# A change to a kernel

A Trainium2 kernel in Tile for eight cores. Each change is traced through the code before it is run; then its result is given, and at the end why.

## The inputs

From the reference program:

~~~python
kernel_name = 'mk_conv_seq_d4_conv_nchw16_8d143f'
~~~

The reference program's inputs, by name, type and shape, before any split over the cores:

~~~text
x: bfloat16 [8, 16, 512, 512]
L0_conv_w1: bfloat16 [16, 16, 3, 3]
L0_conv_b1: bfloat16 [16]
L0_conv_w2: bfloat16 [16, 16, 3, 3]
L0_conv_b2: bfloat16 [16]
L1_conv_w1: bfloat16 [16, 16, 3, 3]
L1_conv_b1: bfloat16 [16]
L1_conv_w2: bfloat16 [16, 16, 3, 3]
L1_conv_b2: bfloat16 [16]
L3_conv_w1: bfloat16 [16, 16, 3, 3]
L3_conv_b1: bfloat16 [16]
L3_conv_w2: bfloat16 [16, 16, 3, 3]
L3_conv_b2: bfloat16 [16]
~~~

## The kernel

This version passes the check below.

~~~python
import numpy as np
import ml_dtypes
import concourse.bass as bass
import concourse.tile as tile
from concourse import mybir
from concourse.libnrt import (
    PhysicalAddress,
    get_dma_mask_from_physical,
    logical_to_physical_core_id,
)
BF = mybir.dt.bfloat16
F32 = mybir.dt.float32
I32 = mybir.dt.int32
ALU = mybir.AluOpType
ACTF = mybir.ActivationFunctionType
AX = mybir.AxisListType
CONVS = ["L0_conv_w1", "L0_conv_w2", "L1_conv_w1", "L1_conv_w2", "L3_conv_w1", "L3_conv_w2"]
BIASES = ["L0_conv_b1", "L0_conv_b2", "L1_conv_b1", "L1_conv_b2", "L3_conv_b1", "L3_conv_b2"]
MAGIC = float(1.5 * 2**23)
def input_shard_spec():
    return {}
def const_tables():
    p = np.arange(128)
    m = np.arange(128)
    cb = np.zeros((128, 648), np.float32)
    cb[:, 0:128] = np.eye(128)
    cb[:, 128:256] = -np.eye(128)
    cb[:96, 256:384] = (p[:96, None] % 16 == m[None, :] % 16)
    cb[:96, 384:390] = (p[:96, None] // 16 == np.arange(6)[None, :])
    cb[:, 392:520] = (p[:, None] // 16 == m[None, :] // 16) & (p[:, None] % 16 == 0)
    cb[:, 520:648] = (p[:, None] // 16 == m[None, :] // 16) & (p[:, None] % 16 == 1)
    cf = np.zeros((128, 128 + 64 + 2), np.float32)
    cf[:, 0:128] = np.eye(128)
    sc = np.arange(64)
    cf[:, 128:192] = (p[:, None] % 16 == sc[None, :] % 16) & (p[:, None] // 32 == sc[None, :] // 16)
    cf[:, 192] = ((p >> 4) & 1) == 0
    cf[:, 193] = ((p >> 4) & 1) == 1
    em = np.ones((8, 128, 12), np.float32)
    q = p >> 5
    r = (p >> 4) & 1
    for c in range(8):
        mt = float(c != 0)
        mb = float(c != 7)
        hm1 = np.where(r == 0, mt, 1.0)
        h31 = np.where(r == 0, 1.0, mb)
        em[c, :, 0] = np.where(q == 0, mt, 1.0)
        em[c, :, 1] = np.where(q == 0, hm1, 1.0)
        em[c, :, 2] = np.where(q == 3, h31, 1.0)
        em[c, :, 3] = np.where(q == 3, mb, 1.0)
        em[c, :, 4] = np.where(q == 2, h31, 1.0)
        em[c, :, 5] = hm1
        em[c, :, 6] = h31
        em[c, :, 7] = mt
        em[c, :, 8] = mb
        em[c, :, 9] = np.where(q == 0, mt, 1.0)
        em[c, :, 10] = np.where(q == 3, mb, 1.0)
        em[c, :, 11] = np.where(q == 0, mt, np.where(q == 3, mb, 1.0))
    return cb.astype(ml_dtypes.bfloat16), cf, em
TA, TB, TC, TD, TE, HM1, H31, MTOP, MBOT, NTOP, NBOT, NTB = range(12)
IDX = {0: 0, 3: 1, 1: 2, 2: 3}
FILL = 20
class Ctx:
    pass
def load_weights(K, ins):
    nc, V, T = K.nc, K.nc.vector, K.nc.tensor
    with K.tc.sbuf_pool(name="pw", bufs=1) as PW:
        w_all = PW.tile([96, 144], BF, name="w_all")
        b_all = PW.tile([96, 1], BF, name="b_all")
        for i in range(6):
            nc.scalar.dma_start(out=w_all[16 * i:16 * i + 16, :], in_=ins[CONVS[i]][:, :, :, :].rearrange("o i a b -> o (i a b)"))
        for i in range(6):
            nc.gpsimd.dma_start(out=b_all[16 * i:16 * i + 16, :], in_=ins[BIASES[i]][:].unsqueeze(1))
        cb, cf = K.cb, K.cf
        wv = w_all[:].rearrange("p (ci t) -> p ci t", t=9)
        wrep = PW.tile([96, 9, 8, 16], BF, name="wrep")
        for rep in range(8):
            V.tensor_copy(wrep[:, :, rep, :], wv.rearrange("p ci t -> p t ci"))
        wt = K.PS.tile([128, 2, 512], F32, name="ps")
        TT = PW.tile([128, 3, 6, 3, 16], F32, name="TT")
        for tap in range(9):
            T.matmul(wt[:, tap // 5, (tap % 5) * 96:(tap % 5) * 96 + 96],
                     lhsT=wrep[:, tap].rearrange("p r c -> p (r c)"), rhs=cb[0:96, 0:96], start=True, stop=True)
        for tap in range(9):
            V.tensor_copy(TT[:, tap // 3, :, tap % 3, :], wt[:, tap // 5, (tap % 5) * 96:(tap % 5) * 96 + 96].rearrange("p (c o) -> p c o", o=16))
        def m(ap):
            return ap.rearrange("p c k o -> p (c k) o")
        W32 = K.W32
        Tk = [m(TT[:, ky]) for ky in range(3)]
        m0, m1 = cf[:, 192:193], cf[:, 193:194]
        tmp = PW.tile([128, 18, 16], F32, name="tmp")
        V.tensor_scalar(tmp[:], Tk[0], m0, None, op0=ALU.mult)
        V.scalar_tensor_tensor(m(W32[:, 0, :, :, 0:16]), Tk[1], m1, tmp[:], op0=ALU.mult, op1=ALU.add)
        V.tensor_scalar(m(W32[:, 0, :, :, 16:32]), Tk[0], m1, None, op0=ALU.mult)
        V.tensor_scalar(m(W32[:, 1, :, :, 0:16]), Tk[2], m0, None, op0=ALU.mult)
        tmp2 = PW.tile([128, 18, 16], F32, name="tmp2")
        V.tensor_scalar(tmp2[:], Tk[1], m0, None, op0=ALU.mult)
        V.scalar_tensor_tensor(m(W32[:, 1, :, :, 16:32]), Tk[2], m1, tmp2[:], op0=ALU.mult, op1=ALU.add)
        bd = PW.tile([96, 6], BF, name="bd")
        V.tensor_scalar(bd[:], cb[0:96, 384:390], b_all[:], None, op0=ALU.mult)
        bt = K.PS.tile([128, 2, 512], F32, name="ps")
        T.matmul(bt[:, 0, 0:6], lhsT=cb[0:96, 256:384], rhs=bd[:], start=True, stop=True)
        V.tensor_copy(K.bv[:], bt[:, 0, 0:6])
def masked_biases(K):
    for l in range(3):
        K.nc.vector.tensor_scalar(K.bm[:, l, :], K.em[:, 0:9], K.bv[:, 2 * l:2 * l + 1], None, op0=ALU.mult)
def conv_mm(K, wl, rows, cols, src, bank):
    for ab in range(2):
        for dx in range(3):
            for t in rows:
                for q in cols:
                    a = src(t, q, ab, dx)
                    if a is None:
                        continue
                    K.nc.tensor.matmul(bank(t)[32 * q:32 * q + 32, :], lhsT=K.W32[32 * t:32 * t + 32, ab, wl, dx, :], rhs=a,
                                       start=(ab == 0 and dx == 0), stop=(ab == 1 and dx == 2), tile_position=(32 * t, 32 * q))
def evac_h(K, l, H, ps2, masks, np_, rows):
    A = K.nc.scalar
    def ev(i0, n, ps, k0, mk):
        o, i = H[0:np_, i0:i0 + n, 1:513], ps[0:np_, k0:k0 + n, :]
        if mk is None:
            A.activation(o, i, ACTF.Relu, bias=K.bv[0:np_, 2 * l:2 * l + 1])
        else:
            A.activation(o, i, ACTF.Relu, bias=K.bm[0:np_, l, mk:mk + 1], scale=K.em[0:np_, mk:mk + 1])
    m0, m3 = masks
    if m0 is None and m3 is None and 3 in rows:
        ev(0, 2, ps2[0], 0, None)
    else:
        ev(0, 1, ps2[0], 0, m0)
        if 3 in rows:
            ev(1, 1, ps2[0], 1, m3)
    if 1 in rows:
        K.alt += 1
        if K.alt % 2 or K.light:
            ev(2, 2, ps2[1], 0, None)
        else:
            K.nc.vector.tensor_scalar(H[0:np_, 2:4, 1:513], ps2[1][0:np_], K.bv[0:np_, 2 * l:2 * l + 1], 0.0, op0=ALU.add, op1=ALU.max)
def evac_res(K, l, pst, n, a, dst, resid, add):
    b2 = K.bv[:, 2 * l + 1:2 * l + 2]
    if a == 0 and not K.light:
        K.nc.vector.scalar_tensor_tensor(dst, pst[0][:, 0:n, :], b2, resid, op0=ALU.add, op1=ALU.add)
    else:
        t = K.RT.tile([128, 2, 512], BF, name="rt")
        K.nc.scalar.activation(t[:, 0:n], pst[a][:, 0:n, :], ACTF.Identity, bias=b2)
        (K.nc.gpsimd if K.light else K.nc.vector).tensor_tensor(dst, t[:, 0:n], resid, op=ALU.add)
def hbank(ps2):
    return lambda s: ps2[IDX[s] // 2][:, IDX[s] % 2, :]
def mm_h(K, wl, rows, cols, src):
    n = 2 if 1 in rows else 1
    ps2 = [K.PS.tile([128, 2, 512], F32, name="ps") for _ in range(n)]
    conv_mm(K, wl, rows, cols, src, hbank(ps2))
    return ps2
B0 = {0: (-3, 3, 4, 3), 1: (-2, 3, 4, 3), 2: (-1, 2, 3, 2)}
B0M = {
    0: {0: (TA, None), 1: (TA, TC), 2: (TB, TD), 3: (None, TD)},
    1: {0: (TA, TC), 1: (TB, TD), 2: (None, None), 3: (None, TE)},
    2: {0: (TB, None), 1: (None, None), 2: (None, TC)},
}
def b0_load(K, idx):
    N0 = K.N0
    for s in range(4):
        lo, hi = (0 if s == 0 else -3), (8 if s == 3 else 11)
        for r in range(2):
            d = N0[32 * s + 16 * r:32 * s + 16 * r + 16]
            K.ldq().dma_start(out=d[:, lo + 3:hi + 3, 1:513], in_=K.xg[r, :, bass.ds(32 * idx + 8 * s + lo, hi - lo), 0, :])
            if s == 0:
                K.ldq().dma_start(out=d[:, 0:3, 1:513], in_=K.xg[r, :, bass.ds((32 * idx + 253) % 256, 3), 0, :])
            if s == 3:
                K.ldq().dma_start(out=d[:, 11:14, 1:513], in_=K.xg[r, :, bass.ds((32 * idx + 32) % 256, 3), 0, :])
def mul(K, ap, col):
    K.nc.vector.tensor_scalar(ap, ap, K.em[0:ap.shape[0], col:col + 1], None, op0=ALU.mult)
def b0_layer(K, l, woff, resid, dst):
    base, step, nv, nu = B0[l]
    Hs = K.H0
    w0 = woff
    def c1(v):
        def src(s, j, ab, dx):
            p = base + step * j + v + ab
            if l == 1 and j == 3 and v >= 2:
                return None
            o = K.n0base(p) + w0 + dx
            return K.N0f[32 * s:32 * s + 32, o:o + 512]
        ps2 = mm_h(K, 2 * l, range(4), range(4), src)
        evac_h(K, l, Hs[v], ps2, B0M[l][v], 96 if (l == 1 and v >= 2) else 128, range(4))
    def c2(u):
        nj = 3 if (l == 1 and u >= 1) else 4
        pst = [K.PS.tile([128, 2, 512], F32, name="ps") for _ in range(2)]
        conv_mm(K, 2 * l + 1, range(nj), range(4),
                lambda j, s, ab, dx: Hs[u + ab][32 * j:32 * j + 32, IDX[s], dx:dx + 512],
                lambda j: pst[j // 2][:, j % 2, :])
        for a in range(2):
            n = min(2, nj - 2 * a)
            evac_res(K, l, pst, n, a, dst(2 * a, n, u), resid(2 * a, n, u), K.nc.vector)
    for v in range(nv):
        c1(v)
        yield "c1"
    for u in range(nu):
        c2(u)
        yield "c2"
def b0_pre(K):
    N0 = K.N0
    mul(K, N0[:, 0:3, 1:513], NTOP)
    mul(K, N0[:, 11:14, 1:513], NBOT)
    def view(l):
        base, step, nv, nu = B0[l]
        def f(j0, n, u):
            i = base + 1 + 3 + u + step * j0
            return N0[:, i:i + step * (n - 1) + 1:step, 1:513]
        return f
    yield from b0_layer(K, 0, 0, view(0), view(0))
    mul(K, N0[:, 1:3, 1:513], NTOP)
    mul(K, N0[:, 11:13, 1:513], NBOT)
    yield from b0_layer(K, 1, 0, view(1), view(1))
def xc_psum(K, m, h):
    ps = K.PL.tile([128, 2, 512], F32, name=K.pln)
    for i in range(2):
        n = K.N0[:, 3 + 4 * m + 2 * h + i]
        K.nc.tensor.matmul(ps[:, i, :], lhsT=K.cb[:, 0:128], rhs=n[:, 1:513], start=True, stop=False)
        K.nc.tensor.matmul(ps[:, i, :], lhsT=K.cb[:, 128:256], rhs=n[:, 0:512], start=False, stop=True)
    return ps
def gmax_to_all(K, col, out):
    V, T = K.nc.vector, K.nc.tensor
    mt = K.PL.tile([128, 2, 512], F32, name=K.pln)
    T.matmul(mt[0:1, 0, 0:128], lhsT=col, rhs=K.cf[:, 0:128], start=True, stop=True)
    g1 = K.P0.tile([1, 1], F32, name=f"g1_{K.uid()}")
    V.tensor_reduce(g1[:], mt[0:1, 0, 0:128], axis=AX.X, op=ALU.max)
    if out is not None:
        bcast(K, g1, out)
    return g1
def bcast(K, g1, out):
    mb = K.PL.tile([128, 2, 512], F32, name=K.pln)
    K.nc.tensor.matmul(mb[:, 0, 0:1], lhsT=K.ones[:], rhs=g1[:], start=True, stop=True)
    K.nc.vector.tensor_copy(out, mb[:, 0, 0:1])
def lsb_consts(K, g, q5):
    V = K.nc.vector
    V.tensor_scalar(q5[:, 0:1], g, float(np.sqrt(2.0)), None, op0=ALU.mult)
    V.tensor_scalar(q5[:, 1:2].bitcast(I32), q5[:, 0:1].bitcast(I32), 0x7F800000, None, op0=ALU.bitwise_and)
    V.tensor_scalar(q5[:, 2:3], q5[:, 1:2], 2.0**-6, None, op0=ALU.mult)
    V.reciprocal(q5[:, 3:4], q5[:, 2:3])
    V.tensor_scalar(q5[:, 3:4], q5[:, 3:4], 1.2, None, op0=ALU.mult)
    V.tensor_scalar(q5[:, 3:4].bitcast(I32), q5[:, 3:4].bitcast(I32), 0x7F800000, None, op0=ALU.bitwise_and)
    V.tensor_scalar(q5[:, 4:5], q5[:, 3:4], q5[:, 3:4], 10.0, op0=ALU.mult, op1=ALU.mult)
    V.tensor_tensor(q5[:, 5:6], q5[:, 2:3], q5[:, 2:3], op=ALU.mult)
def l2(K, L2, q5, gm, known=None):
    nc = K.nc
    V, A, G, T = nc.vector, nc.scalar, nc.gpsimd, nc.tensor
    lsb, inv, thr, l2q = q5[:, 2:3], q5[:, 3:4], q5[:, 4:5], q5[:, 5:6]
    MM = range(2)
    t1, t2, k, k1b, k2b, U = L2.t1, L2.t2, L2.k, L2.k1b, L2.k2b, L2.U
    def fl(a):
        return a.rearrange("p u w -> p (u w)")
    def v8(a):
        return a.rearrange("p u (b w) -> p u b w", w=8)
    def red(eng, o, a):
        eng.tensor_reduce(o, a.rearrange("p u (b w) -> p b u w", w=8), axis=AX.XY, op=ALU.add)
    for m in MM:
        for h in range(2):
            xc = xc_psum(K, m, h)
            A.activation(t1[m][:, 2 * h:2 * h + 2], xc[:], ACTF.Copy)
    if known is None:
        V.tensor_reduce(gm[:, 0:1], fl(t1[0][:]), axis=AX.X, op=ALU.max, apply_absolute_value=True)
        gmax_to_all(K, gm[:, 0:1], L2.gall[:])
        lsb_consts(K, L2.gall[:], q5)
    else:
        lsb_consts(K, known, q5)
    for m in MM:
        V.tensor_scalar(t2[m][:], t1[m][:], inv, MAGIC, op0=ALU.mult, op1=ALU.add)
        V.tensor_scalar(k[:, m], t2[m][:], MAGIC, None, op0=ALU.subtract)
        for ch, kb in ((1, k2b), (0, k1b)):
            for h in range(2):
                pk = K.PL.tile([128, 2, 512], F32, name=K.pln)
                for i in range(2):
                    T.matmul(pk[:, i, :], lhsT=K.cb[:, 392 + 128 * ch:520 + 128 * ch], rhs=k[:, m, 2 * h + i, :], start=True, stop=True)
                A.activation(kb[:, m, 2 * h:2 * h + 2, :], pk[:], ACTF.Copy)
    if known is None:
        V.tensor_reduce(gm[:, 1:2], fl(t1[1][:]), axis=AX.X, op=ALU.max, apply_absolute_value=True)
    for m in MM:
        G.tensor_tensor(t2[m][:], k[:, m], k2b[:, m], op=ALU.mult)
    red(V, U[:, 0, 0], k[:, 0])
    red(V, U[:, 0, 1], k[:, 1])
    for m in MM:
        V.tensor_tensor(t1[m][:], k[:, m], k1b[:, m], op=ALU.mult)
        red(V, U[:, 1, m], t1[m][:])
    for m in MM:
        red(V, U[:, 2, m], t2[m][:])
    sp = K.PL.tile([128, 2, 512], F32, name=K.pln)
    for u in range(3):
        T.matmul(sp[:, 0, 64 * u:64 * u + 64], lhsT=U[:, u].rearrange("p m b -> p (m b)"), rhs=K.cf[:, 128:192], start=True, stop=True)
    Sg = L2.Sg
    V.tensor_copy(Sg[:].rearrange("p u s c -> p (u s c)"), sp[:, 0, 0:192])
    S0, S1, S2 = Sg[:, 0], Sg[:, 1], Sg[:, 2]
    A1, A2, A11, A12, A22 = S0[:, :, 0], S0[:, :, 1], S1[:, :, 0], S2[:, :, 0], S2[:, :, 1]
    cnt = [0]
    def new():
        cnt[0] += 1
        return L2.sc[:, cnt[0] - 1, :]
    def tt(a, b, op, o=None):
        o = new() if o is None else o
        V.tensor_tensor(o, a, b, op=op)
        return o
    def cen(a, x1, x2):
        mm = tt(x1, x2, ALU.mult)
        V.scalar_tensor_tensor(mm, a, 64.0, mm, op0=ALU.mult, op1=ALU.subtract)
        return mm
    def bc(a):
        return a.unsqueeze(2).to_broadcast([128, 4, 16])
    pq = L2.pq
    c1, c2_, u1, u2, u3, u4 = (b[:] for b in L2.bg)
    tt(S0, bc(A1), ALU.mult, u1)
    tt(S0, bc(A2), ALU.mult, u2)
    C11, C12, C22 = cen(A11, A1, A1), cen(A12, A1, A2), cen(A22, A2, A2)
    V.scalar_tensor_tensor(c1, S1, 64.0, u1, op0=ALU.mult, op1=ALU.subtract)
    V.scalar_tensor_tensor(c2_, S2, 64.0, u2, op0=ALU.mult, op1=ALU.subtract)
    Dt = tt(C11, C22, ALU.mult)
    d2 = tt(C12, C12, ALU.mult)
    tt(c1, bc(C22), ALU.mult, u1)
    tt(c2_, bc(C12), ALU.mult, u2)
    tt(Dt, d2, ALU.subtract, Dt)
    tt(c2_, bc(C11), ALU.mult, u3)
    tt(c1, bc(C12), ALU.mult, u4)
    z = new()
    V.tensor_scalar(z, Dt, 0.0, None, op0=ALU.is_equal)
    tt(u1, u2, ALU.subtract, u1)
    tt(Dt, z, ALU.add, Dt)
    tt(u3, u4, ALU.subtract, u3)
    rec = new()
    V.reciprocal(rec, Dt)
    zi = new()
    V.tensor_scalar(zi, z, -1.0, 1.0, op0=ALU.mult, op1=ALU.add)
    zl = new()
    V.tensor_scalar(zl, z, l2q, None, op0=ALU.mult)
    tt(rec, zi, ALU.mult, rec)
    tt(S1, bc(zl), ALU.mult, u2)
    tt(S2, bc(zl), ALU.mult, u4)
    tt(u1, bc(rec), ALU.mult, u1)
    tt(u3, bc(rec), ALU.mult, u3)
    tt(u1, u2, ALU.add, pq[:, 0])
    tt(u3, u4, ALU.add, pq[:, 1])
    def rep(i, src):
        V.tensor_copy(L2.rep[i][:], src.unsqueeze(2).to_broadcast([128, 4, 2, 16]))
    def back(idx, dst, pt, exp=1):
        for i in idx:
            T.matmul(pt[:, 0, 128 * i:128 * i + 128], lhsT=L2.rep[i][:].rearrange("p s r c -> p (s r c)"), rhs=K.cf[:, 0:128], start=True, stop=True)
    rep(0, pq[:, 0])
    rep(1, pq[:, 1])
    pt = K.PL.tile([128, 2, 512], F32, name=K.pln)
    back((0, 1), None, pt)
    A.activation(L2.P[:, 0:2].rearrange("p a b -> p (a b)"), pt[:, 0, 0:256], ACTF.Copy)
    tt(pq[:, 0], bc(A1), ALU.mult, u1)
    tt(pq[:, 1], bc(A2), ALU.mult, u2)
    V.tensor_scalar(zi, zi, 1.0 / 64.0, None, op0=ALU.mult)
    tt(u1, u2, ALU.add, u1)
    tt(S0, bc(z), ALU.mult, u2)
    tt(S0, u1, ALU.subtract, u1)
    tt(u1, bc(zi), ALU.mult, u1)
    tt(u1, u2, ALU.add, pq[:, 2])
    rep(2, pq[:, 2])
    pt = K.PL.tile([128, 2, 512], F32, name=K.pln)
    back((2,), None, pt)
    A.activation(L2.P[:, 2], pt[:, 0, 256:384], ACTF.Copy)
    def b8(i, m):
        return L2.P[:, i, 64 * m:64 * m + 64].unsqueeze(1).unsqueeze(3).to_broadcast([128, 4, 64, 8])
    for m in MM:
        G.tensor_tensor(v8(t2[m][:]), v8(k2b[:, m]), b8(1, m), op=ALU.mult)
    for m in MM:
        V.tensor_tensor(v8(t1[m][:]), v8(k1b[:, m]), b8(0, m), op=ALU.mult)
    nf, f2 = new(), new()
    V.tensor_scalar(nf, C11, 0.0, None, op0=ALU.not_equal)
    V.tensor_scalar(f2, C22, 0.0, None, op0=ALU.not_equal)
    tt(nf, f2, ALU.max, nf)
    for m in MM:
        V.tensor_tensor(v8(t1[m][:]), v8(t1[m][:]), b8(2, m), op=ALU.add)
    for m in MM:
        V.tensor_tensor(t1[m][:], t1[m][:], t2[m][:], op=ALU.add)
        A.activation(fl(t1[m][:]), fl(t1[m][:]), ACTF.Identity, bias=K.magic[:])
        A.activation(fl(k2b[:, m]), fl(t1[m][:]), ACTF.Identity, bias=K.nmagic[:])
        V.tensor_tensor(k1b[:, m], k2b[:, m], k[:, m], op=ALU.subtract)
        A.activation(fl(t2[m][:]), fl(k1b[:, m]), ACTF.Square)
    for m in MM:
        red(V, U[:, 0, m], t2[m][:])
    lp = K.PL.tile([128, 2, 512], F32, name=K.pln)
    T.matmul(lp[:, 0, 0:64], lhsT=U[:, 0].rearrange("p m b -> p (m b)"), rhs=K.cf[:, 128:192], start=True, stop=True)
    V.tensor_scalar(u1.rearrange("p s c -> p (s c)"), lp[:, 0, 0:64], thr, None, op0=ALU.is_le)
    tt(u1, bc(nf), ALU.mult, u1)
    V.tensor_copy(L2.repb[:], u1.unsqueeze(2).to_broadcast([128, 4, 2, 16]))
    mk = k2b
    for m in MM:
        pt = K.PL.tile([128, 2, 512], F32, name=K.pln)
        T.matmul(pt[:, 0, :], lhsT=L2.repb[64 * m:64 * m + 64].rearrange("p s r c -> p (s r c)"),
                 rhs=K.cb[64 * m:64 * m + 64, 64 * m:64 * m + 64].unsqueeze(2).to_broadcast([64, 64, 8]), start=True, stop=True)
        A.activation(mk[:, m, 0, :], pt[:, 0, :], ACTF.Copy)
        V.tensor_tensor(k1b[:, m], k1b[:, m], mk[:, m, 0, :].unsqueeze(1).to_broadcast([128, 4, 512]), op=ALU.mult)
        V.tensor_tensor(k[:, m], k[:, m], k1b[:, m], op=ALU.add)
        V.tensor_scalar(K.rr[:, 1 + 4 * m:5 + 4 * m, :], k[:, m], lsb, None, op0=ALU.mult)
def l2_tiles(pool):
    L = Ctx()
    L.t1 = [pool.tile([128, 4, 512], F32, name=f"t1{m}") for m in range(2)]
    L.t2 = [pool.tile([128, 4, 512], F32, name=f"t2{m}") for m in range(2)]
    L.k = pool.tile([128, 2, 4, 512], BF, name="k")
    L.k1b = pool.tile([128, 2, 4, 512], BF, name="k1b")
    L.k2b = pool.tile([128, 2, 4, 512], BF, name="k2b")
    L.gall = pool.tile([128, 1], F32, name="gall")
    L.repb = pool.tile([128, 4, 2, 16], BF, name="repb")
    for nm, sh in (("U", [128, 3, 2, 64]), ("Sg", [128, 3, 4, 16]), ("sc", [128, 14, 4]), ("pq", [128, 3, 4, 16]), ("P", [128, 3, 128])):
        setattr(L, nm, pool.tile(sh, F32, name=nm))
    L.bg = [pool.tile([128, 4, 16], F32, name=f"bg{i}") for i in range(6)]
    L.rep = [pool.tile([128, 4, 2, 16], F32, name=f"rep{i}") for i in range(3)]
    return L
def run(gen, n=None):
    k = 0
    for _ in gen:
        k += 1
        if n is not None and k >= n:
            return True
    return False
def b0_x3(K):
    V = K.nc.vector
    for a, b in ((3, 7), (7, 11), (2, 3), (11, 12)):
        n = K.N0[:, a:b, 0:512]
        V.tensor_tensor(n, n, K.rr[:, a - 2:b - 2, :], op=ALU.add)
    K.nc.vector.memset(K.N0[:, 2:12, 512:513], 0.0)
    mul(K, K.N0[:, 2:3, 0:512], NTOP)
    mul(K, K.N0[:, 11:12, 0:512], NBOT)
def b0_l3(K):
    def resid(j0, n, u):
        i = 3 + 2 * j0 + u
        return K.N0[:, i:i + 2 * (n - 1) + 1:2, 0:512]
    def dst(j0, n, u):
        i = 2 * j0 + u
        return K.O0[:, i:i + 2 * (n - 1) + 1:2, :]
    yield from b0_layer(K, 2, -1, resid, dst)
def group(tile_, b0, J):
    g = Ctx()
    g.b0, g.J, g.late = b0, J, b0 > 1
    n = 2 + 12 * J * 514
    g.Nf = tile_[:, 0:n]
    g.N = tile_[:, 2:n].rearrange("p (a j w) -> p a j w", j=J, w=514)
    g.base = lambda p, j: 2 + (p * J + j) * 514
    return g
def clear_pads(E, g):
    E.memset(g.Nf[:, 0:2], 0.0)
    E.memset(g.N[:, :, :, 0:1], 0.0)
    E.memset(g.N[:, :, :, 513:514], 0.0)
    E.memset(g.N[32:64, 9:12, :, 1:513], 0.0)
    E.memset(g.N[64:96, 9:12, :, 1:513], 0.0)
def clear_n0(K):
    V = K.nc.vector
    V.memset(K.N0f[:, 0:2], 0.0)
    V.memset(K.N0[:, :, 0:1], 0.0)
    V.memset(K.N0[:, :, 513:514], 0.0)
def load_masks(K, idx):
    K.nc.sync.dma_start(out=K.em[:], in_=K.em_d[bass.ds(idx, 1), :].rearrange("a (p f) -> (a p) f", p=128))
def verdict(K, mm, g8, q5, q5t, flag):
    V = K.nc.vector
    V.tensor_reduce(mm[:, 0:1], g8[:, :, 0], axis=AX.X, op=ALU.max)
    V.tensor_reduce(mm[:, 1:2], g8[:, :, 1], axis=AX.X, op=ALU.min)
    V.tensor_reduce(mm[:, 2:3], g8[:, :, 1], axis=AX.X, op=ALU.max)
    bcast(K, mm[:, 0:1], K.gtrue[:])
    lsb_consts(K, K.gtrue[:], q5t)
    V.tensor_tensor(mm[:, 1:2], mm[:, 1:2], q5t[0:1, 2:3], op=ALU.not_equal)
    V.tensor_tensor(mm[:, 2:3], mm[:, 2:3], q5t[0:1, 2:3], op=ALU.not_equal)
    V.tensor_tensor(mm[:, 1:2], mm[:, 1:2], mm[:, 2:3], op=ALU.max)
    V.tensor_copy(flag, mm[:, 1:2])
def recompute(K, out, rrd, q5t, gm):
    tc, V, S = K.tc, K.nc.vector, K.nc.sync
    outk = out.rearrange("b ch (k s u r) w -> k s r ch u b w", k=8, s=4, r=2)
    def b0(idx):
        clear_n0(K)
        load_masks(K, idx)
        masked_biases(K)
        b0_load(K, idx)
        run(b0_pre(K))
    with tc.sbuf_pool(name="f2", bufs=1) as F2:
        L2 = l2_tiles(F2)
        with tc.For_i(0, 8, 1) as idx:
            b0(idx)
            l2(K, L2, q5t, gm, known=K.gtrue[:])
            for s in range(4):
                S.dma_start(out=rrd[bass.ds(32 * idx + 8 * s, 8)].rearrange("n p w -> p n w"), in_=K.rr[32 * s:32 * s + 32, 1:9, :])
    with tc.sbuf_pool(name="f3", bufs=1) as F3:
        K.O0 = F3.tile([128, 8, 512], BF, name="O0f")
        def put(idx, u, O, b0_, J):
            for s in range(4):
                for r in range(2):
                    S.dma_start(out=outk[bass.ds(idx, 1), s, r, :, u, b0_:b0_ + J, :].rearrange("a c b w -> (a c) b w"), in_=O[32 * s + 16 * r:32 * s + 16 * r + 16])
        with tc.For_i(0, 8, 1) as idx:
            b0(idx)
            for s in range(4):
                lo, hi = (0 if s == 0 else -1), (8 if s == 3 else 9)
                q = slice(32 * s, 32 * s + 32)
                S.dma_start(out=K.rr[q, 1 + lo:1 + hi, :], in_=rrd[bass.ds(32 * idx + 8 * s + lo, hi - lo)].rearrange("n p w -> p n w"))
                if s == 0:
                    S.dma_start(out=K.rr[q, 0, :], in_=rrd[bass.ds((32 * idx + 255) % 256, 1)].rearrange("n p w -> (n p) w"))
                if s == 3:
                    S.dma_start(out=K.rr[q, 9, :], in_=rrd[bass.ds((32 * idx + 32) % 256, 1)].rearrange("n p w -> (n p) w"))
            halo_rows(K)
            b0_x3(K)
            run(b0_l3(K))
            for u in range(8):
                put(idx, u, K.O0[:, u:u + 1, :], 0, 1)
            for b, J in ((1, 4), (5, 3)):
                g = group(K.NA, b, J)
                g.late = True
                clear_pads(V, g)
                sg_load(K, g, idx)
                run(sg_pre(K, g))
                def after(u, g=g, J=J, b=b):
                    o = g.base(u, 0)
                    put(idx, u, g.Nf[:, o:o + 512 * J].rearrange("p (j w) -> p j w", j=J), b, J)
                run(sg_l3(K, g, after))
def halo_rows(K):
    V = K.nc.vector
    V.memset(K.rrh[32:64], 0.0)
    V.memset(K.rrh[64:96], 0.0)
    V.tensor_copy(K.rrh[0:32], K.rr[0:32, 0, :])
    V.tensor_copy(K.rrh[96:128], K.rr[96:128, 9, :])
def sg_load(K, g, idx):
    N, J, b0 = g.N, g.J, g.b0
    def ld(s, r, p0, n, pair):
        d = N[32 * s + 16 * r:32 * s + 16 * r + 16]
        K.ldq().dma_start(out=d[:, p0, :, 1:513], in_=K.xg[r, :, bass.ds(pair, 1), b0:b0 + J, :].rearrange("c a b w -> c (a b) w"))
    if g.late:
        for j in range(J):
            for s in range(4):
                for r in range(2):
                    n = 9 if s < 3 else 8
                    K.ldq().dma_start(out=N[32 * s + 16 * r:32 * s + 16 * r + 16, 0:n, j, 1:513], in_=K.xg[r, :, bass.ds(32 * idx + 8 * s, n), b0 + j, :])
    for u in range(0 if g.late else 9):
        for s in range(4 if u < 8 else 3):
            for r in range(2):
                ld(s, r, u, 1, 32 * idx + 8 * s + u)
    for r in range(2):
        for i in range(3):
            ld(0, r, 9 + i, 1, (32 * idx + 255 - i) % 256)
            ld(3, r, 9 + i, 1, (32 * idx + 32 + i) % 256)
SRC1 = {"h1": {0: (9, 0), 3: (9, 10)}, "h2": {0: (10, 9), 3: (10, 11)}, "h3": {0: (11, 10)}}
for _v in range(8):
    SRC1[_v] = {s: (_v, _v + 1) if _v < 7 or s < 3 else (7, 9) for s in range(4)}
def c2_src(u):
    if u == "h1":
        d = {0: (("h2", 0), ("h1", 0)), 3: ((7, 3), ("h1", 3))}
        return {0: d[0], 1: d[0], 2: d[0], 3: d[3]}
    if u == "h2":
        d = {0: (("h3", 0), ("h2", 0)), 3: (("h1", 3), ("h2", 3))}
        return {0: d[0], 1: d[0], 2: d[0], 3: d[3]}
    if u == 0:
        return {s: ((7, s - 1) if s else ("h1", 0), (0, s)) for s in range(4)}
    return {s: ((u - 1, s), (u, s)) for s in range(4)}
ORDER = {
    0: [("c1", 0), ("c1", 1), ("c2", 1), ("c1", 2), ("c2", 2), ("c1", 3), ("c2", 3), ("c1", 4), ("c2", 4), ("c1", 5), ("c2", 5), ("c1", 6), ("c2", 6),
        ("c1", 7), ("c2", 7), ("c1", "h1"), ("c2", 0), ("c1", "h2"), ("c2", "h1"), ("c1", "h3"), ("c2", "h2")],
    1: [("c1", 1), ("c1", 2), ("c2", 2), ("c1", 3), ("c2", 3), ("c1", 4), ("c2", 4), ("c1", 5), ("c2", 5), ("c1", 6), ("c2", 6), ("c1", 7), ("c2", 7),
        ("c1", 0), ("c2", 1), ("c1", "h1"), ("c2", 0), ("c1", "h2"), ("c2", "h1")],
    2: [("c1", 2), ("c1", 3), ("c2", 3), ("c1", 4), ("c2", 4), ("c1", 5), ("c2", 5), ("c1", 6), ("c2", 6), ("c1", 7), ("c2", 7), ("c1", 0), ("c1", 1),
        ("c2", 1), ("c2", 2), ("c1", "h1"), ("c2", 0)],
}
def hmask(l, v):
    if v == 7:
        return (None, H31)
    return {"h1": (HM1, MBOT), "h2": (MTOP, MBOT), "h3": (MTOP, None)}.get(v, (None, None))
def sg_layer(K, g, l, after=None, dst=None):
    J, woff = g.J, (-1 if l == 2 else 0)
    seq = ORDER[l]
    last = {}
    for i, (kind, u) in enumerate(seq):
        if kind == "c2":
            for pr in c2_src(u).values():
                for (h, _s) in pr:
                    last[h] = i
    where = {}
    for i, (kind, u) in enumerate(seq):
        if kind == "c1":
            H = K.hfree.pop(0)
            where[u] = H
            rows = dict(SRC1[u])
            if (l == 1 and u == "h2") or (l == 2 and u == "h1"):
                rows.pop(3)
            def src(s, j, ab, dx):
                o = g.base(rows[s][ab], j) + woff + dx
                return g.Nf[32 * s:32 * s + 32, o:o + 512]
            order = [s for s in (0, 1, 2, 3) if s in rows]
            ps2 = mm_h(K, 2 * l, order, range(J), src)
            evac_h(K, l, H, ps2, hmask(l, u), 32 * J, rows)
        else:
            sm = c2_src(u)
            pst = [K.PS.tile([128, 2, 512], F32, name="ps") for _ in range(2)]
            conv_mm(K, 2 * l + 1, range(J), range(4),
                    lambda j, s, ab, dx: where[sm[s][ab][0]][32 * j:32 * j + 32, IDX[sm[s][ab][1]], dx:dx + 512],
                    lambda j: pst[j // 2][:, j % 2, :])
            pos = {"h1": 9, "h2": 10}.get(u, u)
            for a in range(2):
                n = min(2, J - 2 * a)
                w0 = 0 if l == 2 else 1
                rs = g.N[:, pos, 2 * a:2 * a + n, w0:w0 + 512]
                d = dst(u)[:, 2 * a:2 * a + n, :] if dst else rs
                evac_res(K, l, pst, n, a, d, rs, K.nc.vector)
            if after:
                after(u)
        yield kind
        for h in [h for h in where if last.get(h, -1) <= i and h in where]:
            if last.get(h, 10**9) <= i:
                K.hfree.append(where.pop(h))
    for h in list(where):
        K.hfree.append(where.pop(h))
def sg_pre(K, g):
    N, J = g.N, g.J
    mul(K, N[:, 9:12, :, 1:513], NTB)
    def edge(u):
        if u == 0:
            for s in range(3):
                K.nc.vector.tensor_copy(N[32 * s:32 * s + 32, 8, :, 1:513], N[32 * s + 32:32 * s + 64, 0, :, 1:513])
    yield from sg_layer(K, g, 0, after=edge)
    mul(K, N[:, 9:11, :, 1:513], NTB)
    yield from sg_layer(K, g, 1)
def sg_max(K, g):
    N, J, V = g.N, g.J, K.nc.vector
    I16 = mybir.dt.int16
    for u in (2, 3, 4, 5, 6, 7, 1, 0):
        t = K.xab[K.xi % 2][:, 0:J]
        K.xi += 1
        V.tensor_tensor(t, N[:, u, :, 1:513], N[:, u, :, 0:512], op=ALU.subtract)
        V.tensor_scalar(t.bitcast(I16), t.bitcast(I16), 0x7FFF, None, op0=ALU.bitwise_and)
        V.tensor_tensor(K.acc[:, 0:J], K.acc[:, 0:J], t, op=ALU.max)
def sg_l3(K, g, after):
    N, J = g.N, g.J
    V = K.nc.vector
    def x3(pos, r):
        n = N[:, pos, :, 0:512]
        V.tensor_tensor(n, n, r.unsqueeze(1).to_broadcast([128, J, 512]), op=ALU.add)
        K.nc.vector.memset(N[:, pos, :, 512:513], 0.0)
    for u in (2, 3, 4, 5, 6, 7, 0):
        x3(u, K.rr[:, 1 + u, :])
        if u == 0:
            for s in range(3):
                V.tensor_copy(N[32 * s:32 * s + 32, 8, :, 0:513], N[32 * s + 32:32 * s + 64, 0, :, 0:513])
    x3(9, K.rrh[:])
    mul(K, N[:, 9, :, 0:512], NTB)
    x3(1, K.rr[:, 2, :])
    def dst(u):
        o = g.base(u, 0)
        return g.Nf[:, o:o + 512 * J].rearrange("p (j w) -> p j w", j=J)
    yield from sg_layer(K, g, 2, after=after, dst=dst)
def kernel(tc, ins, outs):
    nc = tc.nc
    x, out = ins["x"][:, :, :, :], outs[0][:, :, :, :]
    V, A, G, S, T = nc.vector, nc.scalar, nc.gpsimd, nc.sync, nc.tensor
    pid = nc.partition_id()
    cb_np, cf_np, em_np = const_tables()
    cb_d = nc.inline_tensor(cb_np, name="cb")
    cf_d = nc.inline_tensor(cf_np, name="cf")
    em_d = nc.inline_tensor(em_np.reshape(8, 128 * 12), name="em")
    rx = nc.dram_tensor("rx", [8, 16, 512, 512], BF)[:, :, :, :]
    rrd = nc.dram_tensor("rrd", [256, 32, 512], BF)[:, :, :]
    rh = [nc.dram_tensor(f"rh{i}", [8, 32, 512], BF)[:, :, :] for i in range(2)]
    K = Ctx()
    K.nc, K.tc = nc, tc
    K.xg = x.rearrange("b ch (p r) w -> r ch p b w", r=2)
    nid = [0]
    def uid():
        nid[0] += 1
        return nid[0]
    K.uid = uid
    from contextlib import ExitStack
    with ExitStack() as st:
        st.enter_context(tc.manual_schedule(engines={mybir.EngineType.SP}))
        P0 = K.P0 = st.enter_context(tc.sbuf_pool(name="p0", bufs=1))
        K.alt = K.xi = 0
        K.light = False
        K.pln = "pl"
        ps_st = ExitStack()
        K.PS = ps_st.enter_context(tc.psum_pool(name="ps", bufs=3))
        K.PL = ps_st.enter_context(tc.psum_pool(name="pl", bufs=1))
        K.cb = P0.tile([128, 648], BF, name="cb")
        K.cf = P0.tile([128, 194], F32, name="cf")
        K.em = P0.tile([128, 12], F32, name="em")
        K.RT = st.enter_context(tc.sbuf_pool(name="rt", bufs=4))
        K.W32 = P0.tile([128, 2, 6, 3, 32], BF, name="W32")
        K.bv = P0.tile([128, 6], F32, name="bv")
        K.bm = P0.tile([128, 3, 9], F32, name="bm")
        K.ones = P0.tile([1, 128], F32, name="ones")
        K.magic = P0.tile([128, 1], F32, name="magic")
        K.nmagic = P0.tile([128, 1], F32, name="nmagic")
        K.N0f = P0.tile([128, 2 + 14 * 514], BF, name="N0")
        K.n0base = lambda p: 2 + (p + 3) * 514
        K.N0 = K.N0f[:, 2:].rearrange("p (a w) -> p a w", w=514)
        K.rr = P0.tile([128, 10, 512], BF, name="rr")
        K.rrh = P0.tile([128, 512], BF, name="rrh")
        K.acc = P0.tile([128, 4, 512], BF, name="acc")
        K.hfree = [P0.tile([128, 4, 514], BF, name=f"H{i}") for i in range(6)]
        K.H0 = [P0.tile([128, 4, 514], BF, name=f"HB{i}") for i in range(4)]
        groups = []
        def add_group(pool, b0, J):
            g = group(pool.tile([128, 2 + 12 * J * 514], BF, name=f"N_{b0}"), b0, J)
            groups.append(g)
            clear_pads(V if g.late else G, g)
            sg_load(K, g, pid)
        qi = [0]
        qs = [S, A]
        def ldq():
            qi[0] += 1
            return qs[qi[0] % len(qs)]
        K.ldq = ldq
        K.em_d = em_d
        load_masks(K, pid)
        G.dma_start(out=K.cb[:], in_=cb_d[:, :])
        G.dma_start(out=K.cf[:], in_=cf_d[:, :])
        V.memset(K.ones[:], 1.0)
        V.memset(K.magic[:], MAGIC)
        V.memset(K.nmagic[:], -MAGIC)
        V.memset(K.acc[:], 0.0)
        clear_n0(K)
        for t in K.hfree + K.H0:
            V.memset(t[:, :, 0:1], 0.0)
            V.memset(t[:, :, 513:514], 0.0)
        b0_load(K, pid)
        load_weights(K, ins)
        masked_biases(K)
        qs[:] = [S]
        add_group(P0, 1, 4)
        K.NA = groups[0].Nf
        sa = sg_pre(K, groups[0])
        for kind in b0_pre(K):
            pass
        q5 = P0.tile([128, 6], F32, name="q5")
        g8 = P0.tile([1, 8, 2], F32, name="g8")
        mm = P0.tile([1, 4], F32, name="mm")
        q5t = P0.tile([128, 6], F32, name="q5t")
        K.gtrue = P0.tile([128, 1], F32, name="gtrue")
        flag = P0.tile([1, 1], I32, name="flag")
        gm = P0.tile([128, 6], F32, name="gm")
        units = [("b0", None, None)] + [("sg", gi, u) for gi in range(2) for u in (3, 4, 5, 6, 7, 1, 2, 0)]
        done = []
        Osrc = {}
        cst = ExitStack()
        cc = cst.enter_context(tc.collective(replica_groups=[list(range(8))], shared_outs=[rh[0], rh[1], g8[:], rx], sems=2 + len(units)))
        outk = out.rearrange("b ch (k s u r) w -> k s r ch u b w", k=8, s=4, r=2)
        rxk = rx.rearrange("b ch (k s u r) w -> k s r ch u b w", k=8, s=4, r=2)
        outm = out.rearrange("b ch (k u e) w -> ch k u b (e w)", u=8, e=2)
        rxm = rx.rearrange("b ch (k u e) w -> ch k u b (e w)", u=8, e=2)
        def send(us):
            for arm in tc.SwitchCoreId([mybir.EngineType.Pool, mybir.EngineType.SP], n=512):
                r = arm.logical % 8
                node = arm.node_id_4
                me = logical_to_physical_core_id(arm.logical, node)
                root0 = arm.logical - r
                root = logical_to_physical_core_id(root0, node)
                if r == 0:
                    cc.wait_entry_barrier(synchronizes=[])
                for ui in us:
                    kind, gi, u = units[ui]
                    O = Osrc[ui]
                    if kind == "b0":
                        sl = lambda ap, k: ap[k, :, :, :, :, 0, :]
                    else:
                        b0, J = groups[gi].b0, groups[gi].J
                        sl = lambda ap, k: ap[k, :, :, :, u, b0:b0 + J, :]
                    if r:
                        pa = PhysicalAddress.from_phys(root)
                        mask = get_dma_mask_from_physical(me, root)
                        cc.remote_dma(sl(rxk, r), O, remote_sem=cc.sems[2 + ui], pid=pa.pnc, routing_id=pa.rid, dma_engine_mask=mask)
                        continue
                    for s in range(4):
                        for rr_ in range(2):
                            o = O[32 * s + 16 * rr_:32 * s + 16 * rr_ + 16, :]
                            nc.sync.dma_start(out=sl(outk, 0)[s, rr_], in_=o.rearrange("p (j w) -> p j w", w=512))
                    n_eng = sum(bin(get_dma_mask_from_physical(logical_to_physical_core_id(root0 + k, node), root)).count("1") for k in range(1, 8))
                    cc.wait_inc(cc.sems[2 + ui], n_eng, acquire=[sl(rxk, k) for k in range(1, 8)])
                    if kind == "b0":
                        for h in range(4):
                            nc.sync.dma_start(out=outm[4 * h:4 * h + 4, 4:32, :, 0, :].rearrange("c k u w -> c k (u w)"),
                                              in_=rxm[4 * h:4 * h + 4, 4:32, :, 0, :].rearrange("c k u w -> c k (u w)"))
                    else:
                        for j in range(J):
                            nc.sync.dma_start(out=outm[:, 4:32, u, b0 + j, :], in_=rxm[:, 4:32, u, b0 + j, :])
        with tc.sbuf_pool(name="l2p", bufs=1) as L2p:
            l2(K, l2_tiles(L2p), q5, gm)
        cc.remote_dma_broadcast_einops(rh[0].rearrange("r p w -> p r w"), K.rr[0:32, 1, :], remote_sem=cc.sems[0], repeat="R p f -> S p R f")
        cc.remote_dma_broadcast_einops(rh[1].rearrange("r p w -> p r w"), K.rr[96:128, 8, :], remote_sem=cc.sems[0], repeat="R p f -> S p R f")
        cc.wait_inc(cc.sems[0], 32, acquire=[rh[0], rh[1]])
        G.dma_start(out=K.rr[32:128, 0, :], in_=K.rr[0:96, 8, :])
        G.dma_start(out=K.rr[0:96, 9, :], in_=K.rr[32:128, 1, :])
        G.dma_start(out=K.rr[96:128, 9, :], in_=rh[0][bass.ds((pid + 1) % 8, 1)].rearrange("a p w -> (a p) w"))
        G.dma_start(out=K.rr[0:32, 0, :], in_=rh[1][bass.ds((pid + 7) % 8, 1)].rearrange("a p w -> (a p) w"))
        halo_rows(K)
        K.light = True
        run(sa, FILL)
        K.light = False
        PB = cst.enter_context(tc.sbuf_pool(name="pb", bufs=1, reuse_waits="tile"))
        K.O0 = PB.tile([128, 8, 512], BF, name="O0")
        K.xab = [PB.tile([128, 4, 512], BF, name=f"xab{i}") for i in range(2)]
        ps_st.close()
        K.pln = "ps"
        K.PS = K.PL = st.enter_context(tc.psum_pool(name="ps4", bufs=4, reuse_waits="tile"))
        b0_x3(K)
        run(b0_l3(K))
        Osrc[0] = K.O0[:].rearrange("p a w -> p (a w)")
        run(sa)
        add_group(PB, 5, 3)
        sg_max(K, groups[0])
        for gi in range(2):
            g = groups[gi]
            if gi:
                run(sg_pre(K, g))
                sg_max(K, g)
            def after(u, g=g, gi=gi):
                o = g.base(u, 0)
                Osrc[1 + 8 * gi + [3, 4, 5, 6, 7, 1, 2, 0].index(u)] = g.Nf[:, o:o + 512 * g.J]
            run(sg_l3(K, g, after))
        V.tensor_reduce(gm[:, 2:3], K.acc[:], axis=AX.XY, op=ALU.max)
        V.tensor_tensor(gm[:, 0:1], gm[:, 0:1], gm[:, 1:2], op=ALU.max)
        V.tensor_tensor(gm[:, 0:1], gm[:, 0:1], gm[:, 2:3], op=ALU.max)
        g1 = gmax_to_all(K, gm[:, 0:1], None)
        mine = P0.tile([1, 2], F32, name="mine")
        V.tensor_copy(mine[:, 0:1], g1[:])
        V.tensor_copy(mine[:, 1:2], q5[0:1, 2:3])
        for ui in range(len(units)):
            if ui == len(units) - 3:
                cc.remote_dma_broadcast_einops(g8[:], mine[:], remote_sem=cc.sems[1], repeat="R p f -> S p R f")
                cc.wait_inc(cc.sems[1], 16, acquire=[g8[:]])
                verdict(K, mm, g8, q5, q5t, flag[:])
            send([ui])
        cst.close()
        bad = nc.values_load(flag[0:1, 0:1], min_val=0, max_val=1)
        with tc.If(bad > 0):
            recompute(K, out, rrd, q5t, gm)
~~~

## The check

Each version is built for the chip and then run in the instruction-level simulator with its race detector on. The run must end, and the outputs must be finite and agree with the reference within bounds. A version can fail by a data race, a semaphore race, a deadlock, NaN or inf, wrong values, a read of memory that it has not written, or a refusal by the build. The simulator fills memory that was never written with NaN and refuses most reads of bytes that still belong to an earlier tile. Tile gives a tile its slot at its first write; tiles of one tag take their slots in the order in which the code first writes them, while other ready work may be reordered; a deadlock over slots is found when the kernel is built.

## Change 1, to the kernel above

~~~diff
--- before.py
+++ after.py
@@ -58,7 +58,7 @@
     return cb.astype(ml_dtypes.bfloat16), cf, em
 TA, TB, TC, TD, TE, HM1, H31, MTOP, MBOT, NTOP, NBOT, NTB = range(12)
 IDX = {0: 0, 3: 1, 1: 2, 2: 3}
-FILL = 20
+FILL = 13
 class Ctx:
     pass
 def load_weights(K, ins):
@@ -440,8 +440,6 @@
     E.memset(g.Nf[:, 0:2], 0.0)
     E.memset(g.N[:, :, :, 0:1], 0.0)
     E.memset(g.N[:, :, :, 513:514], 0.0)
-    E.memset(g.N[32:64, 9:12, :, 1:513], 0.0)
-    E.memset(g.N[64:96, 9:12, :, 1:513], 0.0)
 def clear_n0(K):
     V = K.nc.vector
     V.memset(K.N0f[:, 0:2], 0.0)
@@ -603,6 +601,8 @@
         K.hfree.append(where.pop(h))
 def sg_pre(K, g):
     N, J = g.N, g.J
+    for q in (32, 64):
+        (K.nc.vector if g.late else K.nc.gpsimd).memset(N[q:q + 32, 9:12, :, 1:513], 0.0)
     mul(K, N[:, 9:12, :, 1:513], NTB)
     def edge(u):
         if u == 0:
@@ -611,15 +611,13 @@
     yield from sg_layer(K, g, 0, after=edge)
     mul(K, N[:, 9:11, :, 1:513], NTB)
     yield from sg_layer(K, g, 1)
-def sg_max(K, g):
+def sg_max(K, g, u):
     N, J, V = g.N, g.J, K.nc.vector
-    I16 = mybir.dt.int16
-    for u in (2, 3, 4, 5, 6, 7, 1, 0):
-        t = K.xab[K.xi % 2][:, 0:J]
-        K.xi += 1
-        V.tensor_tensor(t, N[:, u, :, 1:513], N[:, u, :, 0:512], op=ALU.subtract)
-        V.tensor_scalar(t.bitcast(I16), t.bitcast(I16), 0x7FFF, None, op0=ALU.bitwise_and)
-        V.tensor_tensor(K.acc[:, 0:J], K.acc[:, 0:J], t, op=ALU.max)
+    t = K.xab[K.xi % 2][:, 0:J]
+    K.xi += 1
+    (V if g.late else K.nc.gpsimd).tensor_tensor(t, N[:, u, :, 1:513], N[:, u, :, 0:512], op=ALU.subtract)
+    K.nc.scalar.activation(t, t, ACTF.Abs)
+    V.tensor_tensor(K.acc[:, 0:J], K.acc[:, 0:J], t, op=ALU.max)
 def sg_l3(K, g, after):
     N, J = g.N, g.J
     V = K.nc.vector
@@ -628,12 +626,14 @@
         V.tensor_tensor(n, n, r.unsqueeze(1).to_broadcast([128, J, 512]), op=ALU.add)
         K.nc.vector.memset(N[:, pos, :, 512:513], 0.0)
     for u in (2, 3, 4, 5, 6, 7, 0):
+        sg_max(K, g, u)
         x3(u, K.rr[:, 1 + u, :])
         if u == 0:
             for s in range(3):
                 V.tensor_copy(N[32 * s:32 * s + 32, 8, :, 0:513], N[32 * s + 32:32 * s + 64, 0, :, 0:513])
     x3(9, K.rrh[:])
     mul(K, N[:, 9, :, 0:512], NTB)
+    sg_max(K, g, 1)
     x3(1, K.rr[:, 2, :])
     def dst(u):
         o = g.base(u, 0)
@@ -795,12 +795,10 @@
         Osrc[0] = K.O0[:].rearrange("p a w -> p (a w)")
         run(sa)
         add_group(PB, 5, 3)
-        sg_max(K, groups[0])
         for gi in range(2):
             g = groups[gi]
             if gi:
                 run(sg_pre(K, g))
-                sg_max(K, g)
             def after(u, g=g, gi=gi):
                 o = g.base(u, 0)
                 Osrc[1 + 8 * gi + [3, 4, 5, 6, 7, 1, 2, 0].index(u)] = g.Nf[:, o:o + 512 * g.J]
~~~

### Trace

1. The hunks in order.
   - `FILL = 13`: fewer steps of generator `sa` run in the light phase.
   - `clear_pads`: two memsets on `N[32:64, 9:12]` and `N[64:96, 9:12]` leave.
   - `sg_pre`: the same two memsets arrive, on VectorE if `g.late`, else on GpSimd.
   - `sg_max`: takes one `u`. The subtract goes to GpSimd for an early group, the bit mask becomes `activation(t, t, ACTF.Abs)`, and the max into `K.acc` stays. It touches `K.xab[0/1]`, tiles of pool `pb`.
   - `sg_l3`: calls `sg_max(K, g, u)` before `x3` for 2..7 and 0, and later for 1.
   - `kernel`: both `sg_max` calls leave.

2. FILL. Layer 0 has 21 yields and layer 1 has 19. Formerly 20 of 40 ran in the light phase, now 13. Is a PSUM tile held across `ps_st.close()`? `mm_h` and the `c2` branch create their tiles and evacuate them before `yield kind`, so nothing is pending. `run` returns at k = 13 and the later `run(sa)` takes the rest. The suspended generator holds some of `K.hfree`, while `b0_l3` uses only `K.H0`. `K.PS` is looked up at each call, so step 14 uses `ps4`. This closes.

3. Moved memsets. Who reads rows 9..11 of partitions 32..95 first? `mul(K, N[:, 9:12, :, 1:513], NTB)`, which follows them in `sg_pre`. `sg_load` writes those rows only for s = 0 and s = 3, partitions 0..31 and 96..127, so there is no overlap. `sa = sg_pre(K, groups[0])` runs nothing until its first `next`, at `run(sa, FILL)`; no earlier line reads these rows. Group 1 and the recompute groups have `late` true and use VectorE. Each memset starts at partition 32 or 64 and spans 32, in SBUF, legal on both engines. Tile orders memset before `mul`. This closes.

4. Operands of the new `sg_max`. For group 0, J = 4: GpSimd reads two `[128,4,512]` bf16 SBUF views and writes `t`, with no PSUM. ScalarE applies Abs in place, bf16 to bf16. The Trainium skill's ScalarE page names abs as a cheap function present in every table set, with a 1 ULP budget. Clearing bit 15 and Abs agree on finite bf16. For J = 3, `K.xab[..][:, 0:3]` fits. The operands are legal.

5. Is the row read before `x3` overwrites it? Trip u = 2: `sg_max` reads columns 0..512 of row 2, then `x3(2)` adds to columns 0..511 and zeros column 512. Middle trip u = 5 is the same. At u = 0 the edge copy into row 8 comes after `x3(0)`, and row 8 is not in the maximum. For u = 1, the lines between change only rows 9 and 8; `sg_max(K, g, 1)` precedes `x3(1)`. Layer 2 overwrites through `dst(u)` only afterwards. The eight rows are those of the old loop, and max is order-free. `gm[:, 2:3]` reduces `K.acc` after both groups. The values hold.

6. Buffer rotation in the main path. `K.xi` alternates 0, 1, 0, ...; use three of `xab[0]` must wait for the max of use one. Tile tracks read-after-write and write-after-read on these tiles across GpSimd, ScalarE and VectorE. `PB` is open from its `enter_context` to `cst.close()`, and both main `sg_l3` runs lie between. This closes for the main path.

7. `sg_l3` has another caller. `recompute` holds `run(sg_l3(K, g, after))` inside `for b, J in ((1, 4), (5, 3))`, within `For_i` under pool `f3`. Before the change no line of `recompute` reached `K.xab`: `sg_max` was called only from `kernel`. Now each group there makes 8 calls, 16 per traced body, and each writes, rewrites and reads `K.xab[K.xi % 2]`. Which tiles are they?

   `K.xab = [PB.tile(...)]` with `PB = cst.enter_context(tc.sbuf_pool(name="pb", ...))`. The sequence at the end is `cst.close()`, then `bad = nc.values_load(...)`, then `with tc.If(bad > 0): recompute(...)`. So `pb` is closed before `recompute` is traced, and nothing reassigns `K.xab`. By contrast, `K.O0`, the other `pb` tile that `recompute` needs, is renewed by `F3.tile(..., name="O0f")`. `K.acc`, `K.rr`, `K.NA` and the H tiles are in `P0`, still open.

8. Does the branch need to be taken for this to matter? The body of `tc.If` is traced and scheduled at build whatever `flag` holds at run time, so a false condition protects only the run, not the build.

9. What the build then faces. After `pb` closes, `recompute` opens `f2` and calls `l2_tiles(F2)`. Bytes per partition: `t1` and `t2` take 4 × 8192 = 32768, and `k`, `k1b`, `k2b` take 3 × 8192 = 24576, so over 56 KiB in the space after `P0` and the other open pools. In `pb`, `O0` is 8192 and each `xab` 4096, so `xab` would lie 8 to 16 KiB into the region if `f2` starts where `pb` started. With pools stacked that way, `f2` covers the bytes of `xab`.

   Tile's release of a tile depends on all of its accessors. The accessors of `xab` now include instructions in the second `For_i`, under `f3`. First writes of `f2` tiles in the first `For_i` need the release of `xab`; that release needs the accesses in the second loop; the second loop waits for the first, since it reads `rrd`, which the first writes. The wait closes on itself.

10. Could the fault take another form? A builder that rejects an access to a tile of a closed pool outright would refuse it instead. If it did neither, the branch untaken at run time would hide the fault. The printed lines do not show the builder's test. With the release rule, the cycle is the form that follows.

11. Weighing. The FILL change, the moved memsets, the Abs and the order against `x3` all close. The one fault is `recompute` reaching `K.xab` after `cst.close()`, present on every schedule because it is traced at build. The forecast is a build-time deadlock over the slots of the closed pool, with an outright refusal the next likeliest form.

Verdict before the run: it deadlocks (chance of passing: 22 in 100).

### Result

The version deadlocked.

~~~text
concourse.bass_interp.DeadlockException: Deadlock detected!
Core 0, ins I-34446, BassTilePoolBoundary (release boundary of pool pb) from kernel.py::819 deadlocked waiting for instruction I-46445, InstTensorTensor from kernel.py::618 to complete in instruction I-34446
Core 0, ins I-34446, BassTilePoolBoundary (release boundary of pool pb) from kernel.py::819 deadlocked waiting for instruction I-41794, InstTensorTensor from kernel.py::618 to complete in instruction I-34446
Core 0, ins I-34446, BassTilePoolBoundary (release boundary of pool pb) from kernel.py::819 deadlocked waiting for instruction I-46442, InstTensorTensor from kernel.py::620 to complete in instruction I-34446
Core 0, ins I-34446, BassTilePoolBoundary (release boundary of pool pb) from kernel.py::819 deadlocked waiting for instruction I-41791, InstTensorTensor from kernel.py::620 to complete in instruction I-34446
Core 0, ins I-34446, BassTilePoolBoundary (release boundary of pool pb) from kernel.py::819 deadlocked waiting for instruction I-46436, InstActivation from kernel.py::619 to complete in instruction I-34446
Core 0, ins I-34446, BassTilePoolBoundary (release boundary of pool pb) from kernel.py::819 deadlocked waiting for instruction I-41785, InstActivation from kernel.py::619 to complete in instruction I-34446
Core 0, ins I-34446, BassTilePoolBoundar
~~~

## Trying a fix

Steps 7 and 9 found it. The release boundary of pool `pb` waits for the subtract (618), Abs (619) and max (620) of `sg_max`, likely those traced in `recompute` after `cst.close()`. The list is cut. A repair keeps `sg_max` out of `recompute`, which never reads `K.acc`.

~~~diff
--- before.py
+++ after.py
@@ -505,5 +505,5 @@
                     o = g.base(u, 0)
                     put(idx, u, g.Nf[:, o:o + 512 * J].rearrange("p (j w) -> p j w", j=J), b, J)
-                run(sg_l3(K, g, after))
+                run(sg_l3(K, g, after, track=False))
 def halo_rows(K):
     V = K.nc.vector
@@ -619,5 +619,5 @@
     K.nc.scalar.activation(t, t, ACTF.Abs)
     V.tensor_tensor(K.acc[:, 0:J], K.acc[:, 0:J], t, op=ALU.max)
-def sg_l3(K, g, after):
+def sg_l3(K, g, after, track=True):
     N, J = g.N, g.J
     V = K.nc.vector
@@ -627,5 +627,6 @@
         K.nc.vector.memset(N[:, pos, :, 512:513], 0.0)
     for u in (2, 3, 4, 5, 6, 7, 0):
-        sg_max(K, g, u)
+        if track:
+            sg_max(K, g, u)
         x3(u, K.rr[:, 1 + u, :])
         if u == 0:
@@ -634,5 +635,6 @@
     x3(9, K.rrh[:])
     mul(K, N[:, 9, :, 0:512], NTB)
-    sg_max(K, g, 1)
+    if track:
+        sg_max(K, g, 1)
     x3(1, K.rr[:, 2, :])
     def dst(u):
~~~

With `track=False` no instruction of `recompute` names `K.xab`, so nothing after the boundary of `pb` holds its release. Both main groups still take all eight rows before `x3`. No tile or count is added. The remaining risk is a fault hidden so far in the GpSimd subtract, the in-place Abs or `FILL = 13`; the trace found their operands and order sound, so a pass is likely. Chance of passing: 88 in 100.

The patched version passed the check.

The run confirms that `track=False` in `recompute` removes the deadlock and that no second fault stood behind it for this check; the patched version was not run on a chip. The patch cures the fault and adds no order. It gives up only a maximum that `recompute` does not use, and the main path keeps all of the change. `FILL = 13`, the moved memsets and the Abs passed together, so none of them was tested alone.

## Why change 1 failed

A pool's release boundary waits for all accessors of its tiles, so an access traced after the pool closes, in the same branch as a later pool on its bytes, leaves the boundary waiting for work that stands behind it. This follows from Tile's release rule and from the branch being scheduled as one unit, and an untaken `tc.If` does not lift it. Before the change `sg_max` was called only from `kernel`, ahead of `cst.close()`, and `recompute` renewed the one `pb` tile it used, `K.O0`.

On a chip. The build stops while the instructions are being ordered, so no program exists and nothing reaches a chip.

The trace in hindsight. The forecast was right. Steps 7 and 8 decided it: the second caller of `sg_l3`, and a branch body traced whatever `flag` holds. Step 9 had the release rule, and with it the link through the later pool: "First writes of `f2` tiles in the first `For_i` need the release of `xab`". The message has the release boundary of `pb` itself waiting. Its printed part names no tile of `f2`, and the address estimate was conditional. Step 10's doubt is settled: the access ends as a deadlock and is not refused outright. The recounts hold: 21 and 19 yields, 16 calls per traced body, 56 KiB. The closings of the `FILL`, memset and Abs edits agree with the pass of the patched version.

To carry over. When a helper gains a use of a scratch tile, list every caller of the helper, those inside conditional blocks included, and check that the tile's pool is still open where each is traced.
